# Splitting the per-tile `q_table` window loads of the main edge loop between the SP and Activation DMA queues

A Trainium2 kernel in raw Bass, reviewed for correctness before it was run.

## The reference

~~~python
import numpy as np
import jax
import jax.numpy as jnp
def _softmax(x, axis=-1):
    return jax.nn.softmax(x, axis=axis)
def _gelu(x):
    return jax.nn.gelu(x, approximate=True)
def _silu(x):
    return jax.nn.silu(x)
def _sigmoid(x):
    return jax.nn.sigmoid(x)
def _layernorm(x, axis=-1, eps=1e-05):
    m = jnp.mean(x, axis=axis, keepdims=True)
    v = jnp.var(x, axis=axis, keepdims=True)
    return (x - m) / jnp.sqrt(v + eps)
def _scatter_add(tgt, idx, src, axis=0):
    return tgt.at[idx].add(src)
def _segment_sum(src, seg, n):
    return jax.ops.segment_sum(src, seg, n)
kernel_name = 'mk_gnn_preln_d1_gnn_r8_4cb004'
def setup_inputs(seed: int=0):
    np.random.seed(seed)
    _w = jnp.asarray
    def _rec_inputs():
        import jax
        import jax.numpy as jnp
        _gk = jax.random.key(seed)
        x = -0.0001006 + 1 * jax.random.normal(jax.random.fold_in(_gk, 1), (6250, 96), jnp.float32)
        src = jax.random.randint(jax.random.fold_in(_gk, 2), (100000,), 0, 6250, jnp.int32)
        dst = jnp.minimum((6250 * jax.random.uniform(jax.random.fold_in(_gk, 3), (100000,)) ** 2.0).astype(jnp.int32), 49999)
        _o = jnp.argsort(dst, stable=True)
        src = src[_o]
        dst = dst[_o]
        edge_attr_4 = 0.000714719 + 1.00021 * jax.random.normal(jax.random.fold_in(_gk, 11), (100000, 4), jnp.float32)
        return (x, src, dst, edge_attr_4)
    x, src, dst, edge_attr_4 = _rec_inputs()
    def _L0_gnn_setup():
        import jax, jax.numpy as jnp
        import numpy as np
        EPS = 1e-05
        def _mlp(h, W, b, gamma, beta):
            h = jax.nn.relu(h @ W + b)
            mu = jnp.mean(h, axis=0)
            var = jnp.mean(jnp.square(h - mu), axis=0)
            return gamma * (h - mu) * jax.lax.rsqrt(var + EPS) + beta
        key = jax.random.key(seed)
        ks = jax.random.split(key, 10)
        N, E, C_in, C_out, E_dim = (6250, 100000, 96, 96, 4)
        x = jax.random.normal(ks[0], (N, C_in), dtype=jnp.float32)
        edge_index = jax.random.randint(ks[1], (2, E), 0, N, dtype=jnp.int64)
        edge_attr = jax.random.normal(ks[2], (E, E_dim), dtype=jnp.float32)
        s = lambda fan_in: 1.0 / np.sqrt(fan_in)
        W_node = jax.random.uniform(ks[3], (C_in, C_out), jnp.float32, -s(C_in), s(C_in))
        b_node = jnp.zeros((C_out,), jnp.float32)
        g_node = jnp.ones((C_out,), jnp.float32)
        beta_node = jnp.zeros((C_out,), jnp.float32)
        W_edge = jax.random.uniform(ks[4], (E_dim, C_out), jnp.float32, -s(E_dim), s(E_dim))
        b_edge = jnp.zeros((C_out,), jnp.float32)
        g_edge = jnp.ones((C_out,), jnp.float32)
        beta_edge = jnp.zeros((C_out,), jnp.float32)
        M_in = 2 * C_in + C_out
        W_msg = jax.random.uniform(ks[5], (M_in, C_out), jnp.float32, -s(M_in), s(M_in))
        b_msg = jnp.zeros((C_out,), jnp.float32)
        g_msg = jnp.ones((C_out,), jnp.float32)
        beta_msg = jnp.zeros((C_out,), jnp.float32)
        return dict(x=x, edge_index=edge_index, edge_attr=edge_attr, W_node=W_node, b_node=b_node, g_node=g_node, beta_node=beta_node, W_edge=W_edge, b_edge=b_edge, g_edge=g_edge, beta_edge=beta_edge, W_msg=W_msg, b_msg=b_msg, g_msg=g_msg, beta_msg=beta_msg)
    _L0_gnn_all = _L0_gnn_setup()
    _L0_gnn_in = {k: v for k, v in _L0_gnn_all.items() if k in ('W_node', 'b_node', 'g_node', 'beta_node', 'W_edge', 'b_edge', 'g_edge', 'beta_edge', 'W_msg', 'b_msg', 'g_msg', 'beta_msg')}
    del _L0_gnn_all
    return {'x': x, 'src': src, 'dst': dst, 'edge_attr_4': edge_attr_4, 'L0_gnn_W_node': _L0_gnn_in['W_node'], 'L0_gnn_b_node': _L0_gnn_in['b_node'], 'L0_gnn_g_node': _L0_gnn_in['g_node'], 'L0_gnn_beta_node': _L0_gnn_in['beta_node'], 'L0_gnn_W_edge': _L0_gnn_in['W_edge'], 'L0_gnn_b_edge': _L0_gnn_in['b_edge'], 'L0_gnn_g_edge': _L0_gnn_in['g_edge'], 'L0_gnn_beta_edge': _L0_gnn_in['beta_edge'], 'L0_gnn_W_msg': _L0_gnn_in['W_msg'], 'L0_gnn_b_msg': _L0_gnn_in['b_msg'], 'L0_gnn_g_msg': _L0_gnn_in['g_msg'], 'L0_gnn_beta_msg': _L0_gnn_in['beta_msg']}
def reference(x, src, dst, edge_attr_4, L0_gnn_W_node, L0_gnn_b_node, L0_gnn_g_node, L0_gnn_beta_node, L0_gnn_W_edge, L0_gnn_b_edge, L0_gnn_g_edge, L0_gnn_beta_edge, L0_gnn_W_msg, L0_gnn_b_msg, L0_gnn_g_msg, L0_gnn_beta_msg):
    import jax
    import jax.numpy as jnp
    def _L0_gnn_ref(x, edge_index, edge_attr, W_node, b_node, g_node, beta_node, W_edge, b_edge, g_edge, beta_edge, W_msg, b_msg, g_msg, beta_msg):
        import jax, jax.numpy as jnp
        import numpy as np
        EPS = 1e-05
        def _mlp(h, W, b, gamma, beta):
            h = jax.nn.relu(h @ W + b)
            mu = jnp.mean(h, axis=0)
            var = jnp.mean(jnp.square(h - mu), axis=0)
            return gamma * (h - mu) * jax.lax.rsqrt(var + EPS) + beta
        node_feat = _mlp(x, W_node, b_node, g_node, beta_node)
        edge_feat = _mlp(edge_attr, W_edge, b_edge, g_edge, beta_edge)
        row, col = (edge_index[0], edge_index[1])
        message = jnp.concatenate([x[row], x[col], edge_feat], axis=1)
        message = _mlp(message, W_msg, b_msg, g_msg, beta_msg)
        agg = jax.ops.segment_sum(message, col, num_segments=node_feat.shape[0])
        return agg + node_feat
    edge_index = jnp.stack([src, dst])
    h = jnp.maximum(_layernorm(x, axis=-1), 0.0)
    x = x + _L0_gnn_ref(h, edge_index, edge_attr_4, L0_gnn_W_node, L0_gnn_b_node, L0_gnn_g_node, L0_gnn_beta_node, L0_gnn_W_edge, L0_gnn_b_edge, L0_gnn_g_edge, L0_gnn_beta_edge, L0_gnn_W_msg, L0_gnn_b_msg, L0_gnn_g_msg, L0_gnn_beta_msg)
    return x
_drawn_inputs = setup_inputs
def setup_inputs(seed=0):
    import zlib
    import numpy as np
    out = dict(_drawn_inputs(seed))
    spreads = {'L0_gnn_b_node': (0.0, 0.576),
     'L0_gnn_g_node': (1.0, 0.6),
     'L0_gnn_beta_node': (0.0, 0.8),
     'L0_gnn_b_edge': (0.0, 0.1),
     'L0_gnn_g_edge': (1.0, 0.2),
     'L0_gnn_beta_edge': (0.0, 0.286),
     'L0_gnn_b_msg': (0.0, 0.1),
     'L0_gnn_g_msg': (1.0, 0.2),
     'L0_gnn_beta_msg': (0.0, 0.1)}
    factors = {}
    for name, (base, spread) in spreads.items():
        noise = np.random.default_rng([zlib.crc32(name.encode()), seed]).standard_normal(out[name].shape)
        drawn = base * np.exp(spread * noise) if base else spread * noise
        out[name] = jnp.asarray(drawn.astype(out[name].dtype))
    for name, factor in factors.items():
        out[name] = (out[name] * factor).astype(out[name].dtype)
    return out
~~~

## The kernel before

This version passed the check below.

Parts that the change does not touch are left out, as marked.

~~~python
import concourse.bass as bass
from concourse import mybir
from contextlib import ExitStack
N, E, C, EF = 6250, 100000, 96, 4
P = 128
TILE = P
TPG = 4
GROUP = TPG * TILE
NG = -(-E // GROUP)
NTILES = NG * TPG
LAST_EDGES = E - (NG - 1) * GROUP
LAST_TILES = -(-LAST_EDGES // TILE)
LAST_ROWS = LAST_EDGES - (LAST_TILES - 1) * TILE
EP = NG * GROUP
WIN = 96
NB = -(-(N + WIN) // P)
NP = NB * P
NQ = -(-NB // 4)
EPS = 1e-5
STACK = (("hi", "hi"), ("hi", "mid"), ("hi", "lo"), ("mid", "hi"), ("mid", "mid"), ("lo", "hi"))
EROWS = EF + 1
KROWS = len(STACK) * EROWS
TWIN = 30
REL_T, REL_G = KROWS, KROWS + 3
KX = KROWS + 6
ROWS, ROW_F = EP // 1024, 1024
ROW_LAST = E - (ROWS - 1) * ROW_F
SPLIT_F = EROWS * EP // P
BODY = 4
LOOPS = NG // BODY
RAW = 12
RING = 60
AHEAD = 3
IDX_W = NTILES
LN_CHUNK = 10
RAW_CHUNK = 2
NODE_CHUNK = -(-N // LOOPS)
GEN_WINS = -(-N // WIN)
M1 = C + 1
RAMP_AT = P
WN_AT = RAMP_AT + WIN
BM_AT = WN_AT + 4 * C
VEC_AT = BM_AT + C
HOT_AT = VEC_AT + 7
PACKED = HOT_AT + TWIN + WIN
P1_LOOPS = NG // 8
P1_TAIL = NG % 8 // 2
Q_LOOPS = 3
RAW_LOOPS = 3
P1_PEELED = Q_LOOPS + RAW_LOOPS
MLP_CHUNK = N // (P1_LOOPS + 1)
HW = WIN + C + 1
W_GATHER, W_SCALES, W_DIAG = (8, 4), 9, 2
def graph_layer(nc, x_rows, x_nodes, x_t, src_cols, dst_cols, dst_rows, row_bases, tile_bases, edge_rows, packed, w_edge,
                out_t):
    fp32, bf16, i32 = mybir.dt.float32, mybir.dt.bfloat16, mybir.dt.int32
    ALU, ACT, AX = mybir.AluOpType, mybir.ActivationFunctionType, mybir.AxisListType.X
    p_table = nc.dram_tensor("p_table", (NP, C), fp32, kind="Internal").ap()
    q_table = nc.dram_tensor("q_table", (NP, C), fp32, kind="Internal").ap()
    x_stack = nc.dram_tensor("x_stack", (KX, EP), bf16, kind="Internal").ap()
    with ExitStack() as ctx:
        def sb(name, shape, dt=fp32):
            return ctx.enter_context(nc.sbuf_tensor(name, shape, dt))
        def sem(name):
            return ctx.enter_context(nc.semaphore(name))
# ... lines 66 to 78 left out
        src_idx = sb("src_idx", [P, NTILES], i32)
        bases = sb("bases", [1, NG + NTILES], i32)
        row_base = sb("row_base", [ROWS, 10], i32)
        r_sb = sb("r_sb", [P, 2, 2 * GROUP])
        rel, rel_sq = r_sb[0:ROWS, 0, :], r_sb[0:ROWS, 1, :]
        hm = sb("hm", [P, BODY, TPG, HW])
        rel_out = hm[:, :, :, :].rearrange("p j t w -> p (j t w)").bitcast(bf16)[0:ROWS, 0:6 * ROW_F].rearrange(
            "p (k f) -> p k f", k=6)
        w3q = sb("w3q", [P, BODY, TPG, C])
        dst_i = w3q[:, :, :, :].rearrange("p j t c -> p (j t c)").bitcast(i32)[0:ROWS, 0:ROW_F]
        hot_n = sb("hot_n", [P, 2, GROUP])
        zeros = sb("zeros", [P, NP // 10])
        gram = sb("gram", [M1, M1])
        gen_i = sb("gen_i", [P, TPG], i32)
        far4 = sb("far4", [P, TPG])
        edge_st = sb("edge_st", [C, NG, 6])
        node_st = sb("node_st", [C, P1_LOOPS + 1, 6])
        ln_buf = sb("ln_buf", [P, 2, 6 * (NB + RAW * TPG)])
# ... lines 97 to 117 left out
        pa = ctx.enter_context(nc.psum_tensor("pa", [P, 2, 512], fp32))
        pb = ctx.enter_context(nc.psum_tensor("pb", [P, 2, 512], fp32))
        pc = ctx.enter_context(nc.psum_tensor("pc", [P, 2, 512], fp32))
        pd = ctx.enter_context(nc.psum_tensor("pd", [P, 2, 512], fp32))
        B_NODE, G_NODE, BT_NODE, G_EDGE, BT_EDGE, G_MSG, BT_MSG = range(7)
# ... lines 123 to 145 left out
        q_kept = sem("q_kept")
        q_stored = sem("q_stored")
        node_made = sem("node_made")
        node_relu = sem("node_relu")
# ... lines 150 to 171 left out
        x_main = [sem(f"x_main{k}") for k in range(2)]
        q_in = [sem(f"q_in{k}") for k in range(4)]
        edge_lin = sem("edge_lin")
        edge_relu = sem("edge_relu")
        hot_lin = sem("hot_lin")
        hot_built = sem("hot_built")
        pre_summed = sem("pre_summed")
        pre_added = sem("pre_added")
        msg_relu = sem("msg_relu")
# ... lines 181 to 205 left out
        N_LN = NB // LN_CHUNK
        N_RAW = RAW // RAW_CHUNK
        N_RAW_EARLY = N_RAW - Q_LOOPS
        def at(i, j):
            return i + j // BODY, j % BODY
        def num(i, j):
            return i * BODY + j
        def exists(i, j):
            return not isinstance(i, int) or 0 <= num(i, j) < NG
        def wait(eng, s, value):
            if not isinstance(value, int) or value > 0:
                eng.wait_ge(s, value)
        def tiles(i, j):
            return LAST_TILES if isinstance(i, int) and num(i, j) == NG - 1 else TPG
        def passes(eng, body):
            body(0)
            with eng.Fori(1, LOOPS - 1) as i:
                body(i)
            body(LOOPS - 1)
        assert MLP_CHUNK * (P1_LOOPS + 1) == N and NQ <= 4 * Q_LOOPS + 1
        assert RAW == 4 * RAW_LOOPS and N_RAW == N_RAW_EARLY + Q_LOOPS
        def p1_passes(eng, body, tail):
# ... lines 228 to 232 left out
        def p1_quads(i, k):
            if not isinstance(i, int) or i >= Q_LOOPS:
                return []
            u = 4 * i + k
            return [q for q in (u, u + 1) if q < NQ and (q == u or u == 4 * Q_LOOPS - 1)]
        def p1_raw_turn(i, k):
            return [NQ + 4 * (i - Q_LOOPS) + k] if isinstance(i, int) and Q_LOOPS <= i < P1_PEELED else []
        def p1_raw_table(i, k):
            return [q for t in p1_raw_turn(i, k) for q in (t - 1, t) if q >= NQ and (q < t or t == NQ + RAW - 1)]
        def p1_raw_ln(i):
            return [N_LN + N_RAW_EARLY + i] if isinstance(i, int) and i < Q_LOOPS else []
        def node_cols(i):
            return min(NODE_CHUNK, N - i * NODE_CHUNK) if isinstance(i, int) else NODE_CHUNK
        def quad(q):
            return min(4, NB - 4 * q) if q < NQ else TPG
        def rows_of(q):
            return zn[:, 4 * q:4 * q + quad(q), :] if q < NQ else raw[:, (q - NQ) * TPG:(q - NQ + 1) * TPG, :]
        def h_of(q):
            return h_t[:, 512 * q:512 * q + 128 * quad(q)] if q < NQ else hot_n[:, q % 2, :]
        def turned(q):
            return pb[0:C, q % 2, 0:128 * quad(q)] if q < NQ else pd[0:C, 1, :]
        def ln_blocks(c):
            if c < N_LN:
# ... lines 256 to 258 left out
        def ln_quads(c):
            if c >= N_LN:
                return range(NQ + (c - N_LN) * RAW_CHUNK, NQ + (c - N_LN + 1) * RAW_CHUNK)
            return [q for q in range(NQ) if c * LN_CHUNK < 4 * q + quad(q) <= (c + 1) * LN_CHUNK]
        def ln_by_act(c):
            return LN_CHUNK // 2 if c < N_LN else 0
# ... lines 265 to 270 left out
        def _(sp):
# ... lines 272 to 281 left out
            sp.dma_start(edge_f, edge_rows).then_inc(edge_in, 16)
            for q in range(NQ):
                sp.wait_ge(p_kept, q + 1)
                sp.dma_start(p_table[512 * q:512 * q + 128 * quad(q), :].rearrange("(b p) c -> p b c", p=P),
# ... lines 286 to 294 left out
                sp.dma_start(x_stack[KROWS + k:KROWS + k + 1, :].rearrange("r (p f) -> p (r f)", p=ROWS),
                             rel_out[:, k, :]).then_inc(rel_stored, 16)
            def load_p1(i, units=4):
                for k in range(units):
                    u = i * 4 + k
                    wait(sp, p1_lin, u - 3)
                    sp.dma_start(xs[0:KROWS, k, :], x_stack[0:KROWS, bass.ts(u, 2 * GROUP)]).then_inc(p1_x[k], 16)
                if isinstance(i, int) and 0 < i <= Q_LOOPS:
                    for q in [q for j in range(4) for q in p1_quads(i - 1, j)]:
                        sp.wait_ge(q_kept, q + 1)
                        sp.dma_start(q_table[512 * q:512 * q + 128 * quad(q), :].rearrange("(b p) c -> p b c", p=P),
                                     rows_of(q)).then_inc(q_stored, 16)
            for i in range(P1_PEELED + 1):
                load_p1(i)
            with sp.Fori(P1_PEELED + 1, P1_LOOPS) as i:
                load_p1(i)
            load_p1(P1_LOOPS, P1_TAIL)
            sp.wait_ge(node_made, P1_LOOPS + 1)
            sp.wait_ge(zeroed, 1)
            sp.dma_start(agg[0:C, :].rearrange("c (a b) -> c a b", b=NP // 10),
                         zeros[0:C, :].unsqueeze(1).to_broadcast([C, 10, NP // 10])).then_inc(agg_zeroed, 16)
            sp.dma_start(agg[C:M1, :].rearrange("c (a b) -> c a b", b=NP // 16),
                         zeros[C:M1, 0:NP // 16].unsqueeze(1).to_broadcast([1, 16, NP // 16])).then_inc(agg_zeroed, 16)
            def load_res(i):
                wait(sp, node_added, i)
                n = node_cols(i)
                sp.dma_start(res[:, 0:n], x_t[:, bass.ds(i * NODE_CHUNK, n)]).then_inc(res_in, 16)
            sp.wait_ge(p1_lin, NG // 2)
            sp.wait_ge(q_stored, 16 * NQ)
            sp.wait_ge(rel_stored, 16 * 6)
            sp.wait_ge(main_ready, 1)
            sp.wait_ge(flag_ready, 1)
            outside = sp.value_load(flag[0:1, 0:1], min_val=0, max_val=2 * P)
            with sp.If(outside < 1):
                for g in range(NG):
                    i, j = at(0, g)
                    if g % 2 == 0:
                        wait(sp, hot_lin, g - 2)
                        sp.dma_start(xs[0:KX, j // 2, :], x_stack[:, g * GROUP:(g + 2) * GROUP]).then_inc(
                            x_main[j // 2], 16)
                        _, at_node = nc.values_load_multi_w_load_instructions(
                            bases[0:1, NG + g * TPG:NG + (g + 2) * TPG], [mybir.EngineType.SP], min_val=0,
                            max_val=N - 1,
                            skip_runtime_bounds_check_because="a node of an edge, below N by the kind of input")
                    wait(sp, pre_summed, g - 3)
                    for t in range(tiles(0, g)):
                        sp.dma_start(w3q[M1:M1 + TWIN, j, t, :],
                                     q_table[bass.ds(at_node[g % 2 * TPG + t], TWIN), :]).then_inc(q_in[j], 16)
                    if j == BODY - 1:
                        load_res(i)
            with sp.Else():
                with sp.Fori(0, NG) as g:
                    sp.wait_ge(gen_turn, g + 1)
                    sp.dma_start(xs[0:KX, 0, 0:GROUP], x_stack[:, bass.ds(g * GROUP, GROUP)]).then_inc(gen_x, 16)
                    sp.dma_start(gen_i[:, :], dst_cols[:, bass.ds(g * TPG, TPG)]).then_inc(gen_dst, 16)
                    sp.dma_start(src_idx[:, 0:TPG], src_cols[:, bass.ds(g * TPG, TPG)]).then_inc(gen_dst, 16)
                passes(sp, load_res)
            for q in range(NQ):
                sp.wait_ge(out_ready, q + 1)
                sp.dma_start(out_t[:, 512 * q:512 * q + nodes(q)], node_t[:, 512 * q:512 * q + nodes(q)]).then_inc(
                    out_stored, 16)
            sp.wait_ge(out_stored, 16 * NQ)
        @block.gpsimd
        def _(pool):
            def gather(g, table, done):
                for t in range(tiles(0, g)):
                    tile = g * TPG + t
                    row_gather(tile % (RING * TPG), table, src_idx[:, tile:tile + 1], done)
            def row_gather(tile, table, idx, done):
                nc.gpsimd.indirect_dma_start(
                    out=ring[:, tile * C:(tile + 1) * C], out_offset=None, in_=table,
                    in_offset=bass.IndirectOffsetOnAxis(ap=idx, axis=0)).then_inc(done, 16)
            pool.wait_ge(src_first, 16)
            for g in range(RAW):
                gather(g, x_rows, raw_done[g // RAW_CHUNK])
            pool.sem_inc(gathered, RAW)
            pool.wait_ge(src_in, 16)
            pool.wait_ge(p_stored, 16 * NQ)
            pool.wait_ge(flag_ready, 1)
            outside = pool.value_load(flag[0:1, 0:1], min_val=0, max_val=2 * P)
            with pool.If(outside < 1):
                for g in range(RAW, NG + AHEAD):
                    if g < NG:
                        if g == node_slot:
                            pool.wait_ge(q_stored, 16 * NQ)
                        if g == splits_slot:
                            pool.wait_ge(stack_stored, 16 * len(STACK))
                        wait(pool, pre_added, g + 1 - RING)
                        gather(g, p_table, gather_done[g % 4])
                    h = g - AHEAD
                    if h >= RAW:
                        pool.wait_ge(gather_done[h % 4], 64 * ((h - RAW) // 4) + 16 * tiles(0, h))
                        pool.sem_inc(gathered, 1)
            with pool.Else():
                pool.wait_ge(q_stored, 16 * NQ)
                pool.wait_ge(p_kept, NQ + RAW)
                with pool.Fori(0, NG) as g:
                    pool.wait_ge(gen_turn, g + 1)
                    pool.wait_ge(gen_dst, g * 32 + 32)
                    pool.sem_inc(gen_claimed, 1)
                    for t in range(TPG):
                        row_gather(t, p_table, src_idx[:, t:t + 1], gen_rows)
                        row_gather(TPG + t, q_table, gen_i[:, t:t + 1], gen_rows)
        @block.scalar
        def _(act):
# ... lines 400 to 403 left out
            act.dma_start(row_base[:, :], row_bases).then_inc(dst_in, 16)
            act.dma_start(bases[:, :], tile_bases).then_inc(dst_in, 16)
            def keep_h(q):
                act.wait_ge(z_turned, q + 1)
# ... lines 408 to 414 left out
            def keep_quads(c):
                for q in ln_quads(c):
                    keep_h(q)
                    if q > 0:
                        keep_p(q - 1)
                if q == NQ - 1:
                    keep_p(q)
            def ln_root(c):
# ... lines 423 to 447 left out
            for k, (_, part) in enumerate(STACK):
                act.dma_start(we_stack[k * EROWS:(k + 1) * EROWS, 0:M1],
                              we_split[:, ("hi", "mid", "lo").index(part), :]).then_inc(we_placed, 16)
            act.wait_ge(p_stored, 16 * NQ)
            act.wait_ge(split_step, 5)
            def p1_unit(i, k):
                u = i * 4 + k
                act.wait_ge(p1_lin, u + 1)
                wait(act, p1_stat, u - 1)
                nc.scalar.activation(r_sb[0:C, k % 2, :], (pa, pb)[k % 2][0:C, :, :].rearrange("c a b -> c (a b)"),
                                     ACT.Relu).then_inc(p1_relu, 1)
                if k == 1:
                    for c in p1_raw_ln(i):
                        ln_root(c)
                for q in p1_raw_turn(i, k):
                    keep_h(q)
                for q in p1_raw_table(i, k):
                    keep_p(q)
                for q in p1_quads(i, k):
                    act.wait_ge(q_made, q + 1)
                    nc.scalar.copy(rows_of(q).rearrange("p b c -> p (b c)"),
                                   pc[:, q % 2, 0:C * quad(q)]).then_inc(q_kept, 1)
            def p1_body(i, units=4):
                for k in range(units):
                    p1_unit(i, k)
                act.wait_ge(node_made, i + 1)
                nc.scalar.activation(node_t[:, bass.ds(i * MLP_CHUNK, MLP_CHUNK)], pd[0:C, 0, 0:MLP_CHUNK], ACT.Relu,
                                     bias=vec[:, B_NODE:B_NODE + 1]).then_inc(node_relu, 1)
            p1_passes(act, p1_body, lambda i: p1_body(i, P1_TAIL))
            act.wait_ge(sqrt_asked, 1)
            nc.scalar.sqrt(sc[:, 4:6], sc[:, 2:4]).then_inc(sqrt_done, 1)
            act.wait_ge(flag_ready, 1)
            outside = act.value_load(flag[0:1, 0:1], min_val=0, max_val=2 * P)
            act.wait_ge(main_ready, 1)
            with act.If(outside < 1):
                def keep_edges(i, j):
                    i, j = at(i, j)
                    if not exists(i, j):
                        return
                    g, n = num(i, j), tiles(i, j) * TILE
                    act.wait_ge(edge_lin, g + 1)
                    wait(act, pre_summed, g - 1)
                    nc.scalar.activation(r_sb[:, j % 2, 0:n], pa[:, j % 2, 0:n], ACT.Relu).then_inc(edge_relu, 1)
                def keep_messages(i, j):
                    i, j = at(i, j)
                    if not exists(i, j):
                        return
                    g, n = num(i, j), tiles(i, j)
                    wait(act, win_summed, g - 3)
                    act.wait_ge(pre_added, g + 1)
                    nc.scalar.activation(hm[:, j, 0:n, WIN:WIN + C],
                                         pc[:, j % 2, 0:n * C].rearrange("p (t c) -> p t c", c=C),
                                         ACT.Relu).then_inc(msg_relu, 1)
                keep_edges(0, 0)
                keep_edges(0, 1)
                keep_messages(0, 0)
                def fast(i):
                    for j in range(BODY):
                        keep_edges(i, j + 2)
                        keep_messages(i, j + 1)
                passes(act, fast)
            with act.Else():
                with act.Fori(0, NG) as g:
                    act.wait_ge(gen_lin, g + 1)
                    nc.scalar.activation(r_sb[0:M1, 0, 0:GROUP], pa[0:M1, 0, :], ACT.Relu).then_inc(gen_relu, 1)
                    act.wait_ge(gen_pre, g + 1)
                    nc.scalar.activation(hm[:, 0, :, WIN:WIN + C],
                                         pc[:, 0, 0:TPG * C].rearrange("p (t c) -> p t c", c=C),
                                         ACT.Relu).then_inc(gen_msg, 1)
            act.wait_ge(sqrt_asked, 2)
            nc.scalar.sqrt(sc[:, 12:13], sc[:, 11:12]).then_inc(sqrt_done, 1)
        @block.tensor
        def _(pe):
            pe.wait_ge(consts_in, 16)
            def turn(q):
                chunk = max(c for c in range(N_LN + N_RAW) if q in ln_quads(c))
                pe.wait_ge(z_ready, chunk + 1)
                if ln_by_act(chunk):
                    pe.wait_ge(z_by_act, chunk + 1)
                wait(pe, h_kept, q - 1 if q < NQ else q)
                for b in range(quad(q)):
                    last = nc.tensor.transpose(turned(q)[:, 128 * b:128 * b + 128], rows_of(q)[:, b, :], ident[:, :])
                last.then_inc(z_turned, 1)
            def table(q, w, made):
                for b in range(quad(q)):
                    last = nc.tensor.matmul(pc[:, q % 2, C * b:C * b + C], h_of(q)[:, 128 * b:128 * b + 128], w[:, :],
                                            start=True, stop=True)
                last.then_inc(made, 1)
            turn(0)
            pe.wait_ge(h_zeroed, 16)
            for q in range(NQ):
                if q + 1 < NQ:
                    turn(q + 1)
                pe.wait_ge(h_kept, q + 1)
                wait(pe, p_kept, q - 1)
                table(q, w1, p_made)
                if q == NQ - 1:
                    pe.wait_ge(bad_ready, 1)
                    nc.tensor.matmul(pd[0:1, 0, 0:4], ones[:, :], bad[:, 4:8], start=True,
                                     stop=True).then_inc(bad_counted, 1)
            pe.wait_ge(p_kept, NQ)
            pe.wait_ge(we_placed, 16 * len(STACK))
            def p1_unit(i, k):
                u = i * 4 + k
                pe.wait_ge(p1_x[k], i * 16 + 16)
                wait(pe, p1_relu, u - 1)
                for half in range(2):
                    last = nc.tensor.matmul((pa, pb)[k % 2][0:M1, half, :], we_stack[:, 0:M1],
# ... lines 556 to 559 left out
                for q in p1_raw_table(i, k):
                    pe.wait_ge(h_kept, q + 1)
                    pe.wait_ge(p_kept, q - 1)
                    pe.wait_ge(q_kept, NQ)
                    table(q, w1, p_made)
                for q in p1_quads(i, k):
                    wait(pe, q_kept, q - 1)
                    table(q, w2, q_made)
            def p1_body(i, units=4):
                for k in range(units):
                    p1_unit(i, k)
                wait(pe, node_relu, i)
                nc.tensor.matmul(pd[0:C, 0, 0:MLP_CHUNK], wn, h_t[:, bass.ds(i * MLP_CHUNK, MLP_CHUNK)],
                                 start=True, stop=True).then_inc(node_made, 1)
            p1_passes(pe, p1_body, lambda i: p1_body(i, P1_TAIL))
# ... lines 575 to 579 left out
            pe.wait_ge(flag_ready, 1)
            outside = pe.value_load(flag[0:1, 0:1], min_val=0, max_val=2 * P)
            pe.wait_ge(main_ready, 1)
            with pe.If(outside < 1):
                def edges(i, j):
                    i, j = at(i, j)
                    if not exists(i, j):
                        return
                    g, n = num(i, j), tiles(i, j)
                    if j % 2 == 0:
                        pe.wait_ge(x_main[j // 2], i * 16 + 16)
                    wait(pe, edge_relu, g - 1)
                    nc.tensor.matmul(pa[:, j % 2, 0:n * TILE], we_stack[:, :],
                                     xs[:, j // 2, j % 2 * GROUP:j % 2 * GROUP + n * TILE],
                                     start=True, stop=True).then_inc(edge_lin, 1)
                    wait(pe, hot_built, g - 1)
                    for t in range(n):
                        at_edge = j % 2 * GROUP + t * TILE
# ... lines 598 to 601 left out
                def products(i, j):
                    i, j = at(i, j)
                    if not exists(i, j):
                        return
                    g, n = num(i, j), tiles(i, j)
                    pe.wait_ge(edge_relu, g + 1)
                    pe.wait_ge(q_in[j], i * (16 * TPG) + 16 * n)
                    wait(pe, msg_relu, g - 1)
                    for t in range(n):
                        last = nc.tensor.matmul(pc[:, j % 2, t * C:(t + 1) * C], r_sb[:, j % 2, t * TILE:(t + 1) * TILE],
                                                w3q[:, j, t, :], start=True, stop=True)
                    last.then_inc(pre_summed, 1)
                def window_sum(i, j):
                    g, n = num(i, j), tiles(i, j)
                    pe.wait_ge(msg_relu, g + 1)
                    wait(pe, win_added, g - 1)
                    pe.wait_ge(hot_built, g + 1)
                    for t in range(n):
# ... lines 620 to 625 left out
                def fast(i):
                    for j in range(BODY):
                        edges(i, j + 2)
                        products(i, j + 1)
                        if isinstance(i, int) and num(i, j) >= NG - 2:
                            keep_clock(W_GATHER[num(i, j) - (NG - 2)])
                        window_sum(i, j)
                passes(pe, fast)
            with pe.Else():
                with pe.Fori(0, NG) as g:
                    pe.wait_ge(gen_turn, g + 1)
                    pe.wait_ge(gen_x, g * 16 + 16)
# ... lines 638 to 640 left out
                    for t in range(TPG):
                        last = nc.tensor.matmul(pc[:, 0, t * C:(t + 1) * C], r_sb[0:M1, 0, t * TILE:(t + 1) * TILE],
                                                w3q[0:M1, 0, 0, :], start=True, stop=True)
                    last.then_inc(gen_sum, 1)
                    pe.wait_ge(gen_msg, g + 1)
# ... lines 646 to 660 left out
            pe.wait_ge(messages_done, 1)
            for q in range(NQ):
                wait(pe, out_ready, q - 3)
                nc.tensor.matmul(out_bank(q), s_diag[:, :], agg[:, 512 * q:512 * q + nodes(q)],
                                 start=True, stop=True).then_inc(out_made, 1)
        @block.vector
        def _(dve):
# ... lines 668 to 672 left out
            V = nc.vector
# ... lines 674 to 727 left out
            V.tensor_copy(we_split[:, 2, :], we5[:, :]).then_inc(we_ready, 1)
            V.tensor_copy(we_stack[0:KX, M1:M1 + TWIN], pk[0:KX, HOT_AT:HOT_AT + TWIN])
            V.tensor_copy(hot_coef[0:KX, :], pk[0:KX, HOT_AT + TWIN:HOT_AT + TWIN + WIN])
            dve.wait_ge(dst_in, 48)
            for k, (at_base, n_base, window) in enumerate(((0, 8, TWIN), (8, 2, WIN))):
                steps_f = ROW_F // n_base
                link(V.tensor_tensor(rel.rearrange("p (b f) -> p b f", b=n_base),
# ... lines 735 to 748 left out
            dve.sem_inc(rel_ready, 1)
            V.memset(w3q[:, :, :, :], 0.0)
            dve.wait_ge(bad_counted, 1)
            V.tensor_reduce(flag[0:1, 0:1], pd[0:1, 0, 0:4], AX, ALU.max).then_inc(flag_ready, 1)
# ... lines 753 to 758 left out
            def p1_body(i, units=4):
                for k in range(units):
                    u = i * 4 + k
                    dve.wait_ge(p1_relu, u + 1)
                    for half in range(2):
                        n = LAST_EDGES if isinstance(i, int) and 2 * u + half == NG - 1 else GROUP
                        last = V.bn_stats(edge_st[:, bass.ds(u * 2 + half, 1), :].rearrange("c a s -> c (a s)"),
                                          r_sb[0:C, k % 2, half * GROUP:half * GROUP + n])
                    last.then_inc(p1_stat, 1)
# ... lines 768 to 772 left out
                dve.wait_ge(node_relu, i + 1)
                V.bn_stats(node_st[:, bass.ds(i, 1), :].rearrange("c a s -> c (a s)"),
                           node_t[:, bass.ds(i * MLP_CHUNK, MLP_CHUNK)]).then_inc(node_stat, 1)
            p1_passes(dve, p1_body, lambda i: p1_body(i, P1_TAIL))
            dve.wait_ge(node_stat, P1_LOOPS + 1)
            V.bn_aggr(sc[:, 6:8], node_st[:, :, :].rearrange("c q s -> c (q s)"))
            dve.wait_ge(p1_stat, NG // 2)
            link(V.bn_aggr(sc[:, 0:2], edge_st[:, :, :].rearrange("c g s -> c (g s)")))
            V.tensor_scalar(sc[:, 2:3], sc[:, 1:2], EPS, None, ALU.add)
# ... lines 782 to 785 left out
            link(V.tensor_tensor(sc[:, 10:11], sc[:, 5:6], vec[:, G_NODE:G_NODE + 1], ALU.mult))
            V.tensor_scalar(w3q[0:C, :, :, :].rearrange("p j t c -> p (j t) c"),
                            w3.unsqueeze(1).to_broadcast([C, BODY * TPG, C]), sc[:, 8:9], None, ALU.mult)
            V.tensor_tensor(sc[:, 9:10], sc[:, 0:1], sc[:, 8:9], ALU.mult)
            link(V.tensor_tensor(sc[:, 13:14], sc[:, 6:7], sc[:, 10:11], ALU.mult))
# ... lines 791 to 796 left out
            V.memset(hm[:, :, :, HW - 1:HW], 1.0)
            dve.wait_ge(p_kept, NQ + RAW)
            dve.wait_ge(shift_made, 1)
            V.tensor_tensor(w3q[C:M1, :, :, :].rearrange("p j t c -> p (j t) c"),
                            pd[C:M1, 0, 0:C].unsqueeze(1).to_broadcast([1, BODY * TPG, C]),
                            bm_row[C:M1, :].unsqueeze(1).to_broadcast([1, BODY * TPG, C]),
                            ALU.add).then_inc(main_ready, 1)
            def add_node(i):
                n = node_cols(i)
                part = node_t[:, bass.ds(i * NODE_CHUNK, n)]
                dve.wait_ge(res_in, i * 16 + 16)
                V.scalar_tensor_tensor(part, part, sc[:, 10:11], res[:, 0:n], ALU.mult,
                                       ALU.add).then_inc(node_added, 1)
            outside = dve.value_load(flag[0:1, 0:1], min_val=0, max_val=2 * P)
            with dve.If(outside < 1):
                def build_hot(i, j):
                    i, j = at(i, j)
                    if not exists(i, j):
                        return
                    g, n = num(i, j), tiles(i, j)
                    dve.wait_ge(hot_lin, g + 1)
                    wait(dve, win_summed, g - 3)
                    V.tensor_scalar(hm[:, j, 0:n, 0:WIN], pb[:, j % 2, 0:n * WIN].rearrange("p (t w) -> p t w", w=WIN),
                                    0.0, None, ALU.max).then_inc(hot_built, 1)
                def add_gathered(i, j):
                    i, j = at(i, j)
                    if not exists(i, j):
                        return
                    g, n = num(i, j), tiles(i, j) * C
                    dve.wait_ge(pre_summed, g + 1)
                    dve.wait_ge(gathered, g + 1)
                    V.tensor_tensor(pc[:, j % 2, 0:n], pc[:, j % 2, 0:n],
                                    ring[:, bass.ds((g % RING) * (TPG * C), n)], ALU.add).then_inc(pre_added, 1)
                def add_sums(i, j, base):
                    g, n = num(i, j), tiles(i, j)
                    dve.wait_ge(win_summed, g + 1)
                    wait(dve, gram_added, g)
                    V.tensor_tensor(gram[:, :], gram[:, :], pd[0:M1, j % 2, WIN:HW], ALU.add).then_inc(gram_added, 1)
                    wait(dve, win_added, g)
                    V.tensor_tensor(agg[:, bass.ds(base, WIN)], agg[:, bass.ds(base, WIN)], pd[0:M1, j % 2, 0:WIN],
                                    ALU.add).then_inc(win_added, 1)
                for j in range(2):
                    build_hot(0, j)
                add_gathered(0, 0)
                def fast(i):
                    for j in range(BODY):
                        base = dve.value_load(bases[0:1, bass.ds(num(i, j), 1)], min_val=0, max_val=N - 1)
                        build_hot(i, j + 2)
                        add_gathered(i, j + 1)
# ... lines 846 to 848 left out
                passes(dve, fast)
                dve.wait_ge(gram_added, NG)
                dve.wait_ge(win_added, NG)
                dve.sem_inc(messages_done, 1)
            with dve.Else():
                dve.wait_ge(src_in, 16)
                dve.sem_inc(gen_turn, 1)
                with dve.Fori(0, NG) as g:
                    dve.wait_ge(gen_dst, g * 32 + 32)
                    V.tensor_copy(far4[:, :], gen_i[:, :]).then_inc(gen_step, 1)
# ... lines 859 to 868 left out
                    with dve.Fori(0, GEN_WINS) as w:
# ... lines 870 to 873 left out
                        V.tensor_scalar(far4[:, :], far4[:, :], -float(WIN), None, ALU.add).then_inc(gen_step, 1)
                        V.tensor_tensor(agg[:, bass.ds(w * WIN, WIN)], agg[:, bass.ds(w * WIN, WIN)],
                                        pd[0:M1, 0, 0:WIN], ALU.add).then_inc(gen_step, 1)
                        dve.wait_ge(gen_step, g * per + w * 2 + 5)
                    V.memset(flag[0:1, 0:1], 0).then_inc(gen_turn, 1)
                dve.wait_ge(gen_turn, NG + 1)
                passes(dve, add_node)
                dve.sem_inc(messages_done, 1)
# ... lines 882 to 897 left out
            dve.wait_ge(node_added, LOOPS)
            for q in range(NQ):
                dve.wait_ge(out_made, q + 1)
                part = node_t[:, 512 * q:512 * q + nodes(q)]
                V.scalar_tensor_tensor(part, out_bank(q), sc[:, 14:15], part, ALU.add,
                                       ALU.add).then_inc(out_ready, 1)
def kernel(**inputs):
    import numpy as _np
    import concourse.bacc as _bacc
    from concourse import mybir as _mybir
    from concourse.bass_utils import run_bass_kernel_spmd as _run
    x, src, dst, ea = (_np.asarray(inputs[k]) for k in ("x", "src", "dst", "edge_attr_4"))
# ... lines 910 to 920 left out
    dst_zero[:E] = dst
    bases = _np.concatenate([dst_zero[::GROUP], dst_zero[::TILE]])[None, :]
    rows = _np.zeros((EROWS, EP), ea.dtype)
    rows[0, :E] = 1.0
# ... lines 925 to 931 left out
    for k, name in enumerate(("b_node", "g_node", "beta_node", "g_edge", "beta_edge", "g_msg", "beta_msg")):
        packed[:C, VEC_AT + k] = w[name]
    for at, rel, n in ((HOT_AT, REL_T, TWIN), (HOT_AT + TWIN, REL_G, WIN)):
        w_at = _np.arange(n)
        low = (1 - w_at * w_at) % 64
        packed[0, at:at + n] = 1 - w_at * w_at - low
        packed[EROWS, at:at + n] = low
        packed[rel, at:at + n] = 2 * w_at
        packed[rel + 1:rel + 3, at:at + n] = -1.0
# ... lines 941 to 959 left out
    for name in list(arrays):
        a = arrays["in_" + name] = _np.ascontiguousarray(arrays.pop(name))
        args.append(nc.dram_tensor("in_" + name, a.shape, _mybir.dt.from_np(a.dtype), kind="ExternalInput").ap())
    args.append(nc.dram_tensor("out_t", (C, N), _mybir.dt.float32, kind="ExternalOutput").ap())
# ... lines 964 to 967 left out
~~~

## The change

Each group of 512 edges needs four 30-row windows of `q_table` in partitions 97 to 126 of `w3q`, and SP issued all four. The change leaves tiles 0 and 1 with SP and gives tiles 2 and 3 to the Activation engine, which halves SP's issue work per group. Activation reads its own two window bases from `bases`, primes the first four groups before its loop, and then loads four groups ahead. Both queues count on the same `q_in[j]`, so the tensor engine's waits stay as they were.

~~~diff
--- before.py
+++ after.py
@@ -336,9 +336,9 @@
                             bases[0:1, NG + g * TPG:NG + (g + 2) * TPG], [mybir.EngineType.SP], min_val=0,
                             max_val=N - 1,
                             skip_runtime_bounds_check_because="a node of an edge, below N by the kind of input")
                     wait(sp, pre_summed, g - 3)
-                    for t in range(tiles(0, g)):
+                    for t in range(2):
                         sp.dma_start(w3q[M1:M1 + TWIN, j, t, :],
                                      q_table[bass.ds(at_node[g % 2 * TPG + t], TWIN), :]).then_inc(q_in[j], 16)
                     if j == BODY - 1:
                         load_res(i)
@@ -497,15 +497,31 @@
                     act.wait_ge(pre_added, g + 1)
                     nc.scalar.activation(hm[:, j, 0:n, WIN:WIN + C],
                                          pc[:, j % 2, 0:n * C].rearrange("p (t c) -> p t c", c=C),
                                          ACT.Relu).then_inc(msg_relu, 1)
+                def load_q(i, j):
+                    i, j = at(i, j)
+                    if not exists(i, j):
+                        return
+                    g = num(i, j)
+                    wait(act, pre_summed, g - 3)
+                    _, at_node = nc.values_load_multi_w_load_instructions(
+                        bases[0:1, bass.ds(g * TPG + NG + 2, 2)], [mybir.EngineType.Activation], min_val=0, max_val=N - 1,
+                        skip_runtime_bounds_check_because="a node of an edge, below N by the kind of input")
+                    for t in range(2, tiles(i, j)):
+                        act.dma_start(w3q[M1:M1 + TWIN, j, t, :],
+                                      q_table[bass.ds(at_node[t - 2], TWIN), :]).then_inc(q_in[j], 16)
+                act.wait_ge(q_stored, 16 * NQ)
+                for g in range(BODY):
+                    load_q(0, g)
                 keep_edges(0, 0)
                 keep_edges(0, 1)
                 keep_messages(0, 0)
                 def fast(i):
                     for j in range(BODY):
                         keep_edges(i, j + 2)
                         keep_messages(i, j + 1)
+                        load_q(i, j + BODY)
                 passes(act, fast)
             with act.Else():
                 with act.Fori(0, NG) as g:
                     act.wait_ge(gen_lin, g + 1)
~~~

## The check

The check is the build for the chip, then a run in the instruction-level simulator with its race detector on. The run must end, and the outputs must be finite and agree with the reference within bounds. The ways it can end:

A. it passes
B. a data race: two accesses to the same memory (SBUF, PSUM or DRAM) that nothing orders, a PSUM bank conflict among them
C. a semaphore race: a wait that different increments can meet, or an increment or clear that is not ordered with a wait and can change what the wait sees
D. deadlock or hang: instructions wait on each other for ever, whether the build finds the cycle, the simulator stops, or the run times out
E. NaN or inf turns up in an output or on the way
F. wrong values: finite, but they differ from the reference by more than the check allows
G. a read of memory that was never written or still holds another tile's data, or an access out of bounds
H. the build refuses the kernel: no space, an operand or instruction that the hardware rules do not allow, or a check of the builder such as low-precision accumulation
I. the chip stops the program with an error

## The review, before the run

Sizes: NG = 196, BODY = 4, LOOPS = 49, LAST_EDGES = 160, so LAST_TILES = 2. Group 195 is (i, j) = (48, 3) and has two tiles.

**Prerequisites of the new loads.**
- `bases`: Activation passes `act.wait_ge(main_ready, 1)`. DVE raises `main_ready` after `dve.wait_ge(dst_in, 48)`. Safe.
- `q_table`: `act.wait_ge(q_stored, 16 * NQ)` waits for 208, which is every increment there is. Safe.
- DVE's `memset` and scaling of `w3q` precede `main_ready`. Safe.

**Reuse of `w3q` slots.** The load for group g waits `pre_summed >= g - 3`, so the products of g - 4 on that slot are done. SP uses the same rule. SP and Activation write disjoint tiles. Safe.

**Deadlock.** At step g, Activation has already waited `pre_added >= g + 2` in `keep_messages`. The new wait, `pre_summed >= g + 1`, is therefore already met. PE needs group g + 4 only at step g + 3. There is no cycle.

**Bounds.**
- The largest `bases` index is 196 + 195·4 + 3 = 979, and the width is 980.
- The padded entries come from `dst_zero` beyond E and should be 0.
- A window ends at most at row 6279 of 6400.

**Build.** Loop-dependent `bass.ds` loads from `bases` already exist on DVE. DMAs with register offsets already exist on SP. The two-value load on Activation looks acceptable.

**Counts on `q_in[j]`, ordinary groups.** Two DMAs come from SP and two from Activation, 64 in all. PE waits `i * (16 * TPG) + 16 * n` with n = 4. The next round on that semaphore starts only after PE has passed this wait, so only all four DMAs can meet it. Safe.

**Counts on `q_in[3]`, last group.** This is the place that deserves the least trust.

SP's program is unrolled with integer g and issues tiles 0 and 1. Activation reaches group 195 through `load_q(i, j + BODY)`, which looks a whole body ahead. `passes` runs body(0), then `Fori(1, LOOPS - 1)`, then body(48).
- In body(48) the target is i = 49, so `exists` is false and nothing is issued.
- Group 195 is therefore loaded on the last Fori trip, i = 47, j = 3. There `i + 1` is a register expression.

`tiles` returns LAST_TILES only when `isinstance(i, int)`, so here it returns TPG = 4. `range(2, 4)` then issues two DMAs that the last group was not meant to have.

The older lookaheads reach at most j + 2, that is groups 192 and 193 from the Fori. They never met this case.

PE handles group 195 in body(48) with integer i, so n = 2 and it waits `q_in[3] >= 48·64 + 32 = 3104`. Before this round the semaphore stands at 3072. Four DMAs can now raise it to 3136: SP's tiles 0 and 1, and Activation's tiles 2 and 3. Nothing orders the two queues.

Activation's 32 alone can meet the wait, as can a mixture of partial counts. PE may then read `w3q[:, 3, 0:2, :]` while SP's windows are still in flight. The Trainium skill, "DMA: Bandwidth & Descriptors", says that a DMA's increments arrive from separate engines and that DMAs sharing a semaphore can fill each other's count.

The stray writes themselves land in tiles 2 and 3, which group 195 does not read. The stale bytes, if any, would be those of group 191 in tiles 0 and 1.

In practice SP may well land first, giving correct values, but the ordering is not guaranteed. A race detector should object to the wait itself. If it works only through happens-before, it would report the DMA write against the matmul read.

**Numerics.** The arithmetic is unchanged.

Chances: A 12%, B 14%, C 66%, D 2%, E 0.5%, F 1.5%, G 1%, H 2.5%, I 0.5%.

Forecast: C

## The result

The version failed with a semaphore race.

~~~text
SemaphoreRace: PE (I-8859) waits for semaphore $169 q_in3 >= 3104, which can be met by SP (I-4352) (incremented it to 3088), SP (I-4357) (incremented it to 3104) and also by Activation (I-7988) (incremented it to 3120), Activation (I-7993) (incremented it to 3136): on hardware the wait may pass after either.
~~~

## The repair

A later version passed the same check. Against the failing version:

~~~diff
--- before.py
+++ after.py
@@ -165,18 +165,19 @@
         p1_x = [sem(f"p1_x{k}") for k in range(4)]
         p1_lin = sem("p1_lin")
         p1_relu = sem("p1_relu")
         p1_stat = sem("p1_stat")
         main_ready = sem("main_ready")
         gather_done = [sem(f"gather_done{k}") for k in range(4)]
         gathered = sem("gathered")
         x_main = [sem(f"x_main{k}") for k in range(2)]
         q_in = [sem(f"q_in{k}") for k in range(4)]
+        q_by_act = [sem(f"q_by_act{k}") for k in range(4)]
         edge_lin = sem("edge_lin")
         edge_relu = sem("edge_relu")
         hot_lin = sem("hot_lin")
         hot_built = sem("hot_built")
         pre_summed = sem("pre_summed")
         pre_added = sem("pre_added")
         msg_relu = sem("msg_relu")
         win_summed = sem("win_summed")
         win_added = sem("win_added")
@@ -501,21 +502,21 @@
                 def load_q(i, j):
                     i, j = at(i, j)
                     if not exists(i, j):
                         return
                     g = num(i, j)
                     wait(act, pre_summed, g - 3)
                     _, at_node = nc.values_load_multi_w_load_instructions(
                         bases[0:1, bass.ds(g * TPG + NG + 2, 2)], [mybir.EngineType.Activation], min_val=0, max_val=N - 1,
                         skip_runtime_bounds_check_because="a node of an edge, below N by the kind of input")
-                    for t in range(2, tiles(i, j)):
+                    for t in range(2, TPG):
                         act.dma_start(w3q[M1:M1 + TWIN, j, t, :],
-                                      q_table[bass.ds(at_node[t - 2], TWIN), :]).then_inc(q_in[j], 16)
+                                      q_table[bass.ds(at_node[t - 2], TWIN), :]).then_inc(q_by_act[j], 16)
                 act.wait_ge(q_stored, 16 * NQ)
                 for g in range(BODY):
                     load_q(0, g)
                 keep_edges(0, 0)
                 keep_edges(0, 1)
                 keep_messages(0, 0)
                 def fast(i):
                     for j in range(BODY):
                         keep_edges(i, j + 2)
@@ -615,19 +616,20 @@
                                                 xs[:, j // 2, at_edge:at_edge + TILE], hot_coef[:, :],
                                                 start=True, stop=True)
                     last.then_inc(hot_lin, 1)
                 def products(i, j):
                     i, j = at(i, j)
                     if not exists(i, j):
                         return
                     g, n = num(i, j), tiles(i, j)
                     pe.wait_ge(edge_relu, g + 1)
-                    pe.wait_ge(q_in[j], i * (16 * TPG) + 16 * n)
+                    pe.wait_ge(q_in[j], i * 32 + 32)
+                    pe.wait_ge(q_by_act[j], i * 32 + 32)
                     wait(pe, msg_relu, g - 1)
                     for t in range(n):
                         last = nc.tensor.matmul(pc[:, j % 2, t * C:(t + 1) * C], r_sb[:, j % 2, t * TILE:(t + 1) * TILE],
                                                 w3q[:, j, t, :], start=True, stop=True)
                     last.then_inc(pre_summed, 1)
                 def window_sum(i, j):
                     g, n = num(i, j), tiles(i, j)
                     pe.wait_ge(msg_relu, g + 1)
                     wait(pe, win_added, g - 1)
~~~

## Which parts matter

Each of these was run through the same check:

- only the part of the repair at lines 174 to 174 (from `edge_lin = sem("edge_lin")`) of the failing version: failed with a semaphore race, as before
- the repair without its part at lines 510 to 512 (from `for t in range(2, tiles(i, j)):`) of the failing version: failed with a semaphore race ("SemaphoreRace: PE (I-8600) waits for semaphore $166 q_in0 >= 32, which can be met by Activation (I-7697) (incremented it to 16), Activation (I-7702) (incremented it to 32) and also by SP (I-273) (incremented it to 48), SP (I-278) (incremented it to 64): on hardware the wait may pass after either.")
- the repair without its part at lines 624 to 624 (from `pe.wait_ge(q_in[j], i * (16 * TPG) + 16 * n)`) of the failing version: deadlocked ("DeadlockException: Deadlock detected! / simulate(): machine quiescent with 22 timeline(s) still parked — deadlock: /   core 0 I-10167: parked on SemWait { wait: SyncWait { sync_type: semaphore, id: 178, ant_name: Some("pre_summed"), wait_mode: sem_ge_imm, wait_value: Some(1), wait_reg: None }, receive_overhead_ns: 0 }")

## Why

**The fault.** The change lets two engines count on `q_in[j]`. As nothing orders the two queues within a round, this is sound only if each of PE's waits needs every increment of its round. That fails for the last group.

NG is 196 and LAST_EDGES is 160, so group 195 has two tiles and is (i, j) = (48, 3). PE handles it in `body(LOOPS - 1)`, where i is the integer 48 and `tiles(i, j)` returns 2. The wait `pe.wait_ge(q_in[j], i * (16 * TPG) + 16 * n)` becomes 48·64 + 32 = 3104 on `q_in3`, the value in the message.

Activation loads that group a whole body earlier, through `load_q(i, j + BODY)`. In `body(48)` the target is i = 49 and `exists` is false. Group 195 is therefore loaded on the last trip of `Fori(1, LOOPS - 1)`, at i = 47, j = 3. There the index is a register value, `isinstance(i, int)` is false, and `tiles` returns TPG. So `range(2, tiles(i, j))` issues two DMAs.

Before this round the semaphore stands at 48·64 = 3072. SP's tiles 0 and 1 add 32, and Activation's tiles 2 and 3 add 32. The simulator saw SP reach 3088 and 3104, then Activation 3120 and 3136. Nothing orders the two queues, so either pair can satisfy the wait. In all other groups PE waits for 64 out of 64, which only all four DMAs can meet.

**What the repair does.** Activation gets its own `q_by_act[j]`. PE waits for `i * 32 + 32` on each semaphore. Each semaphore then has one incrementing engine, and each wait needs all of that engine's DMAs up to that round. This is a cure: PE cannot read tiles 0 and 1 of `w3q` before SP's windows have landed.

The runs show that the parts belong together:
- The new semaphores alone change nothing.
- Without the Activation hunk, PE waits for 32 on `q_in0` while four DMAs raise it to 64. The race moves to the first round. There Activation was seen to come first, at 16 and 32.
- Without the PE hunk the kernel deadlocks. By the code, PE stands in `products` for group 0 at `q_in[0] >= 64`, ahead of that group's `pre_summed` increment. SP has given 32. SP's next increment of `q_in[0]` is for group 4, behind `wait(sp, pre_summed, g - 3)`, which is `pre_summed >= 1`. PE waits for SP's later load, and SP waits for PE. Activation's increments go to `q_by_act[0]`, which nobody reads.

The change from `tiles(i, j)` to `TPG` in `range` alters nothing that is issued. Every group `load_q` reaches already gave 4: the priming calls, the integer body 0 and all register trips. It makes the text say what the code did. In that hunk the semaphore name is what acts. No run separates the two lines.

**Smaller repairs, not run.** PE could wait `i * (16 * TPG) + 16 * TPG` on the shared semaphore, since four DMAs are issued for every group. Alternatively, the load of group 195 could be kept out of the Fori, so that SP's 32 would be the only increments.

**Not settled.** No run shows whether the failing version's output was numerically right. In the simulated order SP came first. Which engine was parked on `pre_summed >= 1` in the printed deadlock line is not stated.

## On a chip

Yes, it could do harm: PE could pass 3104 on Activation's 32, or on a mix of partial counts, and multiply with the stale windows of group 191 in tiles 0 and 1 of `w3q`, giving wrong messages for some or all of the last 160 edges and no error. This rests on the code and on the Trainium skill, "DMA: Bandwidth & Descriptors", which says that DMAs in flight on one semaphore can fill each other's count. How often it would happen is not shown.

## The review in hindsight

The forecast was right, and the cause and the group fit the tool's message: it prints 3104 and 3136, and its first increment, to 3088, implies the 3072. The deciding step was asking in which trip each engine reaches group 195: "Group 195 is therefore loaded on the last Fori trip, i = 47, j = 3. There `i + 1` is a register expression." From this it followed that `tiles` gives 4 on Activation and 2 on PE for the same group.

The review also separated the ordinary groups, where 64 of 64 must arrive, from the last one. Sharing a semaphore was therefore not condemned as such. It noted too that the older lookaheads stop at group 193 from the Fori and so never met the short group there.

No real flaw shows against the evidence. The review left some weight on a plain data race, in case the detector reported the DMA write against the matmul read instead of the wait.

## What to carry to other kernels

When a second queue starts to increment a semaphore, compute for every round, the short last one above all, whether the wait needs all the increments that can have arrived. If it needs fewer, and nothing orders the two queues, different engines can meet it. A semaphore per queue keeps the two engines' counts apart, but check that each wait still needs every increment that can have arrived on its semaphore, since DMAs of one queue can fill each other's count too, and that producer and consumer counts change together. When a lookahead is made longer, check again which trip handles the last item, because a helper that shortens it only for an integer index gives the full size inside a hardware loop.
